# Four-layer graph network: edge messages, window sums, MLP and layer norm

A Trainium2 kernel in raw Bass, and a series of changes to it. Each change is traced through the code, then its result is given.

The edges are cut into 28 chunks of 3712, and VectorE ranks 23 of each chunk's 29 edge columns by source block while GpSimd scatters 20-word records into `records` by indirect DMA. SP reads the sorted records back into `slots`; VectorE and TensorE turn them into one-hot picks and bf16 stacks, which ScalarE stores for the later layers. For each batch of four tiles TensorE forms the messages in PSUM, ScalarE or VectorE applies the relu, and TensorE sums them by target into a window that VectorE adds to `z_cols`. Each layer then runs an MLP, a layer norm and a residual update in five groups and rewrites the node table. Counting semaphores order the engines, and `Chain` makes an engine wait for its own last instruction.

## The inputs

The reference program's inputs, by name, type and shape:

~~~text
x: float32 [3125, 128]
src: int32 [103125]
dst: int32 [103125]
edge_attr_16: float32 [103125, 16]
L0_gnn_We: float32 [16, 128]
L0_gnn_be: float32 [128]
L0_gnn_W1: float32 [4, 128, 128]
L0_gnn_b1: float32 [4, 128]
L0_gnn_W2: float32 [4, 128, 128]
L0_gnn_b2: float32 [4, 128]
L0_gnn_ln_g: float32 [4, 128]
L0_gnn_ln_b: float32 [4, 128]
~~~

## The kernel

This version passes the check below. Parts that the changes do not touch are left out, as marked.

~~~python
import concourse.bass as bass
from concourse import mybir
from contextlib import ExitStack
F32 = mybir.dt.float32
BF16 = mybir.dt.bfloat16
FP8 = mybir.dt.float8e4
U8 = mybir.dt.uint8
I32 = mybir.dt.int32
ALU = mybir.AluOpType
ACT = mybir.ActivationFunctionType
AX = mybir.AxisListType
NODES, HID = 3125, 128
EDGES, FEATS = 103125, 16
LAYERS = 4
EPS = 1e-5
P = 128
NB = 125
BLOCKS = NODES // NB
BPG = 5
GROUPS = BLOCKS // BPG
GN = NB * BPG
GF = BPG * HID
GA, GB = 3 * NB, 2 * NB
EPP = 29
CE = P * EPP
CHUNKS = -(-EDGES // CE)
TAIL0 = EDGES - CE
OVERLAP = (CHUNKS - 1) * CE - TAIL0
DIRECT = 6
SORTED = EPP - DIRECT
SPARE = 1
FILLED = BLOCKS + SPARE
FETCHED = SPARE + DIRECT
TILES = FILLED + DIRECT
SLOTS = P * TILES
SORT_SLOTS = P * FILLED
ROWS = SORT_SLOTS + P * SORTED
REC = 20
TB = 4
BATCHES = -(-TILES // TB)
ACT_BATCHES = BLOCKS // TB
RING = 4
FIRST_PART = 17
AHEAD = 2
WIN = 128
ZW = NODES + WIN
WINDOWS = -(-NODES // WIN)
PAIRS = CHUNKS // 2
STACK = 6 * FEATS
NO_BLOCK, NOWHERE = 31.0, -1.0e6
# ... lines 51 to 53 left out
    def __init__(self, eng, sem):
        self.eng, self.sem, self.base, self.n = eng, sem, 0, 0
    def at(self, base):
        self.base, self.n = base, 0
    def __call__(self, ins):
        self.n += 1
        ins.then_inc(self.sem, 1)
        self.eng.wait_ge(self.sem, self.base + self.n)
def gnn_kernel(nc, x, src, dst, attr, we, be, w1, b1, w2, b2, ln_g, ln_b, out):
    ctx = ExitStack()
    with ctx:
        def sb(name, shape, dt=F32):
            return ctx.enter_context(nc.sbuf_tensor(name, shape, dt))
        def sem(name):
            return ctx.enter_context(nc.semaphore(name))
        table = nc.dram_tensor("table", (NODES, HID), F32, kind="Internal").ap()
        records = nc.dram_tensor("records", (CHUNKS * ROWS, REC), F32, kind="Internal").ap()
        stacks = nc.dram_tensor("stacks", (CHUNKS, STACK, SLOTS), BF16, kind="Internal").ap()
        picks = nc.dram_tensor("picks", (CHUNKS, NB, BLOCKS * P), U8, kind="Internal").ap()
# ... lines 73 to 104 left out
        EC = CHUNKS * EPP
# ... lines 106 to 172 left out
        psum = ctx.enter_context(nc.psum_tensor("psum", [P, 8 * 512], F32))
# ... lines 174 to 177 left out
        s_const = sem("consts_made")
        s_zero = sem("zeros_made")
        s_ends = sem("ends_loaded")
        s_x = sem("x_loaded")
        s_we = sem("we_loaded")
        s_par = sem("params_loaded")
        s_cleared = sem("records_cleared")
        s_prep = sem("prep_steps")
        s_prep_pe = sem("prep_products")
        s_masked = sem("overlap_masked")
        s_attr = [sem(f"attr_loaded{n}") for n in range(2)]
        s_rank = sem("rank_steps")
        s_tot = sem("totals_ready")
# ... lines 191 to 219 left out
        s_z2p = sem("update_summed")
        s_upd = sem("update_steps")
        s_var = sem("variance_ready")
        s_std = sem("deviation_ready")
        s_scale = sem("scale_ready")
        s_norm = sem("normalized")
        s_h = sem("h_ready")
        s_tab = sem("table_rows_ready")
        s_parts = sem("parts_ready")
        s_part1 = sem("part_1_ready")
        s_part2 = sem("part_2_ready")
        s_rest = sem("rest_ready")
        s_htr = sem("h_transposed")
# ... lines 233 to 254 left out
        def blocks(ap):
            return ap.rearrange("p (b f) -> p b f", b=BPG)
        def apart(eng):
            eng.sem_inc(s_apart, 1)
        def flat_free(a):
            return a[:, :, :].rearrange("p b t -> p (b t)")
        def flat(a):
            return a.rearrange("(o n) -> o n", o=1)
        def attr_of(k):
            if isinstance(k, int) and k == CHUNKS - 1:
                a = attr[TAIL0:EDGES, :]
            else:
                a = attr[bass.ds(k * CE, CE), :]
            return a.rearrange("(p t) f -> p t f", t=EPP)
        blk = ctx.enter_context(nc.Block())
        @blk.sync
        def _(sp):
            for rows, e in ((dst_i, dst), (src_i, src)):
                last = (CHUNKS - 1) * EPP
                sp.dma_start(rows[:, 0:last].rearrange("p (k t) -> p k t", t=EPP),
                             e[0:(CHUNKS - 1) * CE].rearrange("(k p t) -> p k t", p=P, t=EPP)).then_inc(s_ends, 16)
                sp.dma_start(rows[:, last:EC], e[TAIL0:EDGES].rearrange("(p t) -> p t", t=EPP)).then_inc(s_ends, 16)
            for n in range(2):
                sp.dma_start(rec[n][:, :, 0:FEATS], attr_of(n)).then_inc(s_attr[n], 16)
            for c in range(GROUPS):
                sp.dma_start(blocks(x_rows[:, c, :]), x_view[c]).then_inc(s_x, 16)
            sp.dma_start(be_all[:, :], flat(be).to_broadcast((NB, HID))).then_inc(s_x, 16)
            sp.dma_start(we_f[:, :], we).then_inc(s_we, 16)
            for n in range(STACK // FEATS):
                sp.dma_start(we_rows[n * FEATS:(n + 1) * FEATS, 0, :], we).then_inc(s_we, 16)
            sp.wait_ge(s_zero, 1)
            sp.dma_start(rec_view[:, 0:SORT_SLOTS, :].rearrange("k (p j) w -> p k (j w)", p=P),
                         zeros[:, :].unsqueeze(1).to_broadcast((P, CHUNKS, FILLED * REC))).then_inc(s_cleared, 16)
            sp.dma_start(w12[:, :].rearrange("p (l n) -> p l n", l=LAYERS)[:, :, 0:HID], w1.rearrange("l k n -> k l n")).then_inc(s_par, 16)
            sp.dma_start(w12[:, :].rearrange("p (l n) -> p l n", l=LAYERS)[:, :, HID:2 * HID], w2.rearrange("l k n -> k l n")).then_inc(s_par, 16)
            with nc.allow_non_contiguous_dma(reason="512 biases, once"):
                sp.dma_start(b1_cols[:, :], b1.rearrange("l n -> n l")).then_inc(s_par, 16)
            sp.dma_start(b2_rows[:, :], b2.rearrange("(o l) n -> o (l n)", o=1).to_broadcast((3, LAYERS * HID))).then_inc(s_par, 16)
            for rows, par in ((g_all, ln_g), (b_all, ln_b)):
                sp.dma_start(rows[:, :], par.rearrange("(o l) n -> o (l n)", o=1).to_broadcast((NB, LAYERS * HID))).then_inc(s_par, 16)
            def store_table(first):
                for c in range(GROUPS):
                    sp.wait_ge(s_tab, first + c + 1)
                    sp.dma_start(table_view[c], blocks(tab_rows[:, c, :])).then_inc(s_table, 16)
            store_table(0)
            def read_slots(k, s, use):
                sp.wait_ge(s_slotfree, k + 1)
                sp.wait_ge(s_attr[s], use * 16)
                sp.wait_ge(s_row, k + 1)
                sp.dma_start(slots[:, FILLED:TILES, :], rec[s][:, SORTED:EPP, :]).then_inc(s_slot, 16)
                sp.wait_ge(s_scat[s], use * (16 * SORTED))
                sp.dma_start(slots[:, 0:FILLED, :].rearrange("p j w -> p (j w)"),
                             rec_view[bass.ds(k, 1), 0:SORT_SLOTS, :].rearrange("o (p j) w -> p (o j w)", p=P)).then_inc(s_slot, 16)
            with sp.Fori(0, PAIRS - 2) as i:
                for s in range(2):
# ... lines 310 to 321 left out
            def load_chunk(l, k, s):
                sp.wait_ge(s_sum, ((l + 1) * CHUNKS + k - 1) * BATCHES)
                sp.dma_start(stack_now[s][:, :], stacks[bass.ds(k, 1)].rearrange("o a b -> (o a) b")).then_inc(s_str[s], 16)
                sp.dma_start(pick_now[s][:, :].bitcast(U8), picks[bass.ds(k, 1)].rearrange("o a b -> (o a) b")).then_inc(s_str[s], 16)
# ... lines 326 to 340 left out
            for c in range(GROUPS):
                sp.wait_ge(s_norm, LAYERS * GROUPS + c + 1)
                sp.dma_start(out_view[c], blocks(x_rows[:, c, :])).then_inc(s_out, 16)
            sp.wait_ge(s_table, 16 * GROUPS * (LAYERS + 1))
            sp.wait_ge(s_out, 16 * GROUPS)
        @blk.gpsimd
        def _(pool):
            G = nc.gpsimd
            G.memset(zeros[:, :], 0.0).then_inc(s_zero, 1)
            G.iota(iota_i[:, :], pattern=[[1, P]], base=0, channel_multiplier=0)
            G.iota(part_i[:, :], pattern=[[0, 1]], base=0, channel_multiplier=1)
# ... lines 352 to 354 left out
            G.memset(ones[:, :], 1.0).then_inc(s_const, 1)
            pool.wait_ge(s_const, 1)
            G.affine_select(out=ident[:, :], in_=ident[:, :], compare_op=ALU.not_equal, fill=1.0,
                            base=0, pattern=[[-1, P]], channel_multiplier=1)
            G.affine_select(out=before_f[:, :], in_=ones[:, :], compare_op=ALU.is_gt, fill=0.0,
                            base=0, pattern=[[1, P]], channel_multiplier=-1).then_inc(s_const, 1)
            last = slice((CHUNKS - 1) * EPP, EC)
            def mask(ap, fill):
                return G.affine_select(out=ap, in_=ap, compare_op=ALU.is_ge, fill=fill,
                                       base=-OVERLAP, pattern=[[1, EPP]], channel_multiplier=EPP)
            pool.wait_ge(s_masked, 1)
            mask(meta[:, last, 1], 0.0)
            mask(dst_f[:, last], NOWHERE).then_inc(s_masked, 1)
            pool.wait_ge(s_masked, 3)
            mask(block_f[:, last], NO_BLOCK).then_inc(s_masked, 1)
            pool.wait_ge(s_cleared, 16)
            def scatter_records(s, tiles):
                for t in tiles:
                    G.indirect_dma_start(out=records, out_offset=bass.IndirectOffsetOnAxis(ap=row_i[s][:, t:t + 1], axis=0),
                                         in_=rec[s][:, t, :], in_offset=None).then_inc(s_scat[s], 16)
            def records_there(k, s, use):
                pool.wait_ge(s_attr[s], use * 16)
                pool.wait_ge(s_row, k + 1)
                apart(pool)
            def scatter_and_gather(k, s, use, use_before):
                records_there(k, s, use)
                scatter_records(s, range(0, FIRST_PART))
                pool.wait_ge(s_table, 16 * GROUPS)
                gather_spare(1 - s, use_before)
                scatter_records(s, range(FIRST_PART, SORTED))
            def gather_spare(s, use):
                pool.wait_ge(s_staged[s], use)
                apart(pool)
                for t in range(FETCHED):
                    G.indirect_dma_start(out=gath[s][:, t * HID:(t + 1) * HID], out_offset=None, in_=table,
                                         in_offset=bass.IndirectOffsetOnAxis(ap=spare_now[s][:, t:t + 1], axis=0),
                                         ).then_inc(s_gath[s], 16)
            records_there(0, 0, 1)
            scatter_records(0, range(SORTED))
            with pool.Fori(0, PAIRS - 1) as i:
                scatter_and_gather(i * 2 + 1, 1, i + 1, i + 1)
                scatter_and_gather(i * 2 + 2, 0, i + 2, i + 1)
            scatter_and_gather(CHUNKS - 1, 1, PAIRS, PAIRS)
            gather_spare(1, PAIRS)
            pool.wait_ge(s_flag, 1)
            flag = pool.value_load(flag_i[0:1, 0:1])
            with pool.Fori(0, LAYERS) as l:
                with pool.If(0 < flag):
                    with pool.Fori(0, EC) as n:
                        pool.wait_ge(s_gtile, l * EC + n + 1)
                        apart(pool)
                        G.indirect_dma_start(out=g_rows, out_offset=None, in_=table,
                                             in_offset=bass.IndirectOffsetOnAxis(ap=g_src[:, 0:1], axis=0)).then_inc(s_ggath, 16)
                n = (l + 1) * GROUPS
                for c in range(GROUPS + 2):
                    if c < GROUPS:
                        pool.wait_ge(s_h, n + c - GROUPS + 1)
                        G.tensor_tensor(out=tab_rows[:, c, :], in0=h_rows[:, c, :], in1=be_wide[:, :], op=ALU.add).then_inc(s_tab, 1)
                    if 1 <= c <= GROUPS:
                        cols = slice((c - 1) * GF, c * GF)
                        pool.wait_ge(s_parts, n + max(c - 2, 0))
                        pool.wait_ge(s_part1, n - GROUPS + c)
                        G.tensor_tensor(out=rest[c % 2][:, :], in0=tab_rows[:, c - 1, :], in1=parts[:, 0, cols], op=ALU.subtract).then_inc(s_rest, 1)
                    if c >= 2:
                        cols = slice((c - 2) * GF, (c - 1) * GF)
                        pool.wait_ge(s_part2, n - GROUPS + c - 1)
                        G.tensor_tensor(out=parts[:, 2, cols], in0=rest[(c - 1) % 2][:, :], in1=parts[:, 1, cols], op=ALU.subtract).then_inc(s_parts, 1)
                with pool.If(l < LAYERS - 1):
                    pool.wait_ge(s_table, (l + 2) * (16 * GROUPS))
                    apart(pool)
                    with pool.Fori(0, PAIRS) as i:
                        for s in range(2):
                            gather_spare(s, (l + 1) * PAIRS + i + 1)
        def start_sums(act, c, count):
            act.wait_ge(s_htr, count)
            nc.scalar.copy(z_cols[:, c * GN:(c + 1) * GN].rearrange("p (b n) -> p b n", b=BPG),
                           blocks(p_tr[:, 0:GF])[:, :, 0:NB]).then_inc(s_zc, 1)
        @blk.scalar
        def _(act):
            S = nc.scalar
            for c in range(GROUPS):
                start_sums(act, c, c + 1)
            def relu_batches(c, last_step):
                for b in range(ACT_BATCHES):
                    act.wait_ge(s_sc, c * BATCHES + b + 1)
                    act.wait_ge(s_sum, c * BATCHES + b + 1)
                    S.activation(msg[b % RING][:, :], bank(b % RING), ACT.Relu).then_inc(s_act, 1)
                    if b == 1:
                        last_step()
            def save_chunk(k, s):
                for b in range(4):
                    act.wait_ge(s_strp, k * 4 + b + 1)
                    lo, hi = b * 8, min(b * 8 + 8, TILES)
                    S.copy(stack_now[s][:, lo * P:hi * P], bank(2 + b % 2).bitcast(BF16)[0:STACK, 0:(hi - lo) * P]).then_inc(s_stc, 1)
                act.wait_ge(s_stc, (k + 1) * 4)
                act.dma_start(stacks[bass.ds(k, 1)].rearrange("o a b -> (o a) b"), stack_now[s][:, :]).then_inc(s_saved, 16)
                act.wait_ge(s_pick, (k + 1) * 7)
                act.dma_start(picks[bass.ds(k, 1)].rearrange("o a b -> (o a) b"), pick_now[s][:, :].bitcast(U8)).then_inc(s_saved, 16)
            with act.Fori(0, PAIRS) as i:
                for s in range(2):
                    k = i * 2 + s
                    save_chunk(k, s)
                    relu_batches(k, lambda: None)
                    act.wait_ge(s_saved, (k + 1) * 32)
                    act.sem_inc(s_savefree, 1)
            act.wait_ge(s_flag, 1)
            act.wait_ge(s_par, 16 * 6)
            def stage(k, s):
                S.copy(spare_now[s][:, :], spare_src[:, bass.ds(k * FETCHED, FETCHED)]).then_inc(s_staged[s], 1)
            def deviation(c, count):
                act.wait_ge(s_var, count)
                S.activation(std[c % 2][:, :], mv[c % 2][:, :, 1], ACT.Sqrt, bias=eps[:, 0:1]).then_inc(s_std, 1)
            def normalize(c, count, z, to):
                act.wait_ge(s_scale, count)
                for b in range(BPG):
                    row = slice(b * HID, (b + 1) * HID)
                    last = S.activation(to[:, row], z[:, row], ACT.Identity, bias=shift[c % 2][:, b:b + 1], scale=rstd[c % 2][:, b:b + 1])
                last.then_inc(s_norm, 1)
# ... lines 473 to 508 left out
                            def next_rows():
                                act.wait_ge(s_left, c * 2 + 1)
                                apart(act)
                                stage(k + 1, 1 - s)
# ... lines 513 to 518 left out
        def _(dve):
            V = nc.vector
            TT = V.tensor_tensor
# ... lines 522 to 535 left out
            V.tensor_copy(iota_f[:, :], iota_i[:, :])
            V.tensor_copy(part_f[:, :], part_i[:, :])
            V.tensor_copy(base_f[:, :], tmp_i[:, :])
            V.tensor_copy(ident_b[:, :], ident[:, :])
            V.tensor_copy(lost_f[:, :], lost_i[:, :])
            prep(V.tensor_copy(before[:, :], before_f[:, :]))
            dve.wait_ge(s_ends, 64)
            prep(V.tensor_copy(dst_f[:, :], dst_i[:, :]))
            by_chunk = lambda a: a.rearrange("p (k t) -> p k t", t=EPP)
            V.tensor_reduce(ends[:, 0, :], by_chunk(dst_f[:, :]), axis=AX.X, op=ALU.min)
            prep(V.tensor_reduce(ends[:, 1, :], by_chunk(dst_f[:, :]), axis=AX.X, op=ALU.max))
            dve.wait_ge(s_prep_pe, 1)
            V.tensor_reduce(span[:, 0:1], bank(0)[0:CHUNKS, 0:P], axis=AX.X, op=ALU.min)
            prep(V.tensor_reduce(span[:, 1:2], bank(0)[0:CHUNKS, P:2 * P], axis=AX.X, op=ALU.max))
            prep(TT(out=span[:, 2:3], in0=span[:, 1:2], in1=span[:, 0:1], op=ALU.subtract))
            dve.wait_ge(s_prep_pe, 2)
            V.tensor_copy(first_i[:, :], bank(1)[0:1, 0:CHUNKS])
            prep(V.tensor_copy(first_row[:, :], bank(1)[0:1, 0:2 * CHUNKS]))
            dve.wait_ge(s_prep_pe, 3)
            prep(V.tensor_copy(first_all[:, :], bank(0)[:, 0:CHUNKS]))
            V.memset(meta[:, :, 3], 0.0)
            prep(V.scalar_tensor_tensor(out=meta[:, :, 1].rearrange("p (k t) -> p k t", t=EPP), in0=by_chunk(dst_f[:, :]), scalar=1.0,
                                        in1=first_all[:, :].unsqueeze(2).to_broadcast((P, CHUNKS, EPP)), op0=ALU.add, op1=ALU.subtract))
            dve.sem_inc(s_masked, 1)
            prep(V.tensor_copy(tmp_a[:, :], src_i[:, :]))
            prep(V.tensor_scalar(tmp_i[:, :], tmp_a[:, :], 1.0 / NB, 0.5 / NB - 0.5, ALU.mult, ALU.add))
            prep(V.tensor_copy(block_f[:, :], tmp_i[:, :]))
            prep(V.scalar_tensor_tensor(out=tmp_a[:, :], in0=block_f[:, :], scalar=-float(NB), in1=tmp_a[:, :], op0=ALU.mult, op1=ALU.add))
            prep(V.tensor_scalar(tmp_b[:, :], tmp_a[:, :], 0.0, None, ALU.is_lt))
            prep(V.scalar_tensor_tensor(out=tmp_b[:, :], in0=tmp_a[:, :], scalar=float(NB), in1=tmp_b[:, :], op0=ALU.is_ge, op1=ALU.subtract))
            TT(out=block_f[:, :], in0=block_f[:, :], in1=tmp_b[:, :], op=ALU.add)
            prep(V.scalar_tensor_tensor(out=tmp_a[:, :], in0=tmp_b[:, :], scalar=-float(NB), in1=tmp_a[:, :], op0=ALU.mult, op1=ALU.add))
            dve.wait_ge(s_masked, 2)
            V.tensor_copy(meta[:, :, 2].bitcast(I32), src_i[:, :])
            V.tensor_scalar(meta[:, :, 0], tmp_a[:, :], 1.0, None, ALU.add).then_inc(s_masked, 1)
            dve.wait_ge(s_masked, 4)
            OWN_STEPS, RANK_STEPS = 2, 15
            rank = Chain(dve, s_rank)
            def rank_own(k):
                rank.at(k * RANK_STEPS)
                rank(TT(out=own[:, :, :], in0=block_all[:, bass.ds(k * EPP, SORTED)].unsqueeze(1).to_broadcast((P, BLOCKS, SORTED)),
                        in1=iota_f[:, 0:BLOCKS].unsqueeze(2).to_broadcast((P, BLOCKS, SORTED)), op=ALU.is_equal))
                rank(V.tensor_tensor_scan(flat_free(run), flat_free(goes_on), flat_free(own), 0.0, ALU.mult, ALU.add))
                dve.sem_inc(s_tot, 1)
            def rank_blocks(k):
                rank.at(k * RANK_STEPS + OWN_STEPS)
                dve.wait_ge(s_pre, 2 * k + 1)
                rank(TT(out=rank_w[:, :, :], in0=run[:, :, :], in1=p_before[0][:, 0:BLOCKS].unsqueeze(2).to_broadcast((P, BLOCKS, SORTED)), op=ALU.add))
                rank(TT(out=rank_w[:, :, :], in0=rank_w[:, :, :], in1=own[:, :, :], op=ALU.mult))
            def rank_over(k):
                rank(V.tensor_reduce(rank1[:, :], rank_w[:, :, :].rearrange("p b t -> p t b"), axis=AX.X, op=ALU.add))
                rank(V.tensor_scalar(over[:, :], rank1[:, :], float(P + 1), None, ALU.is_ge))
                rank(V.tensor_tensor_scan(over_run[:, :], ones[:, 0:SORTED], over[:, :], 0.0, ALU.mult, ALU.add))
                dve.sem_inc(s_tot, 1)
            def rank_rows(k, s):
                edges = bass.ds(k * EPP, SORTED)
                dve.wait_ge(s_pre, 2 * k + 2)
                V.tensor_scalar(tile_f[:, :], block_f[:, edges], -1.0, float(BLOCKS), ALU.mult, ALU.add)
                rank(V.scalar_tensor_tensor(out=rr[:, :], in0=over_run[:, :], scalar=p_before[1][:, 0:1], in1=rank1[:, :], op0=ALU.add, op1=ALU.subtract))
                TT(out=tile_f[:, :], in0=tile_f[:, :], in1=over[:, :], op=ALU.mult)
                rank(TT(out=rr[:, :], in0=rr[:, :], in1=over[:, :], op=ALU.mult))
                TT(out=tile_f[:, :], in0=tile_f[:, :], in1=block_f[:, edges], op=ALU.add)
                rank(TT(out=rr[:, :], in0=rr[:, :], in1=rank1[:, :], op=ALU.add))
                TT(out=most[:, :], in0=most[:, :], in1=rr[:, :], op=ALU.max)
                V.tensor_scalar(bad_f[:, :], rr[:, :], float(P + 1), None, ALU.is_ge)
                rank(V.scalar_tensor_tensor(out=row_f[:, :], in0=rr[:, :], scalar=float(FILLED), in1=tile_f[:, :], op0=ALU.mult, op1=ALU.add))
                V.scalar_tensor_tensor(out=bad_f[:, :], in0=rank1[:, :], scalar=1.0, in1=bad_f[:, :], op0=ALU.is_lt, op1=ALU.add)
                rank(V.tensor_scalar(up[:, :], row_f[:, :], -1.0, float(SORT_SLOTS + FILLED), ALU.mult, ALU.add))
                V.tensor_scalar(row_f[:, :], row_f[:, :], -float(FILLED), None, ALU.add)
                rank(TT(out=up[:, :], in0=up[:, :], in1=lost_f[:, :], op=ALU.add))
                rank(TT(out=up[:, :], in0=up[:, :], in1=bad_f[:, :], op=ALU.mult))
                rank(TT(out=row_f[:, :], in0=row_f[:, :], in1=up[:, :], op=ALU.add))
                V.tensor_copy(rec[s][:, :, FEATS:REC].bitcast(I32), meta[:, bass.ds(k * EPP, EPP), :].bitcast(I32))
                TT(out=row_i[s][:, :], in0=row_f[:, :], in1=base_f[:, edges], op=ALU.add).then_inc(s_row, 1)
                assert rank.n == RANK_STEPS - OWN_STEPS
            UNPACK_STEPS = 4
            unp = Chain(dve, s_unp)
            def unpack_chunk(k, s):
                unp.at(k * UNPACK_STEPS)
                stack = lambda n, m=1: stack_rows[:, :, n * FEATS:(n + m) * FEATS]
                feat = slots[:, :, 0:FEATS]
                dve.wait_ge(s_savefree, k + 1)
                dve.wait_ge(s_slot, (k + 1) * 32)
                apart(dve)
                V.tensor_copy(local_b[:, :], slots[:, 0:BLOCKS, FEATS]).then_inc(s_local, 1)
                V.tensor_copy(spare_now[s][:, :], slots[:, BLOCKS:TILES, FEATS + 2].bitcast(I32)).then_inc(s_staged[s], 1)
                unp(V.tensor_copy(stack(0), feat))
                unp(TT(out=a_left[:, :, :], in0=feat, in1=stack(0), op=ALU.subtract))
                V.tensor_copy(stack(1), stack(0))
                V.tensor_copy(stack(2), stack(0))
                unp(V.tensor_copy(stack(3), a_left[:, :, :]))
                V.tensor_copy(stack(4), stack(3))
                unp(TT(out=stack(5), in0=a_left[:, :, :], in1=stack(3), op=ALU.subtract))
                dve.sem_inc(s_stackrows, 1)
                V.tensor_copy(targets[:, bass.ds(k * TILES, TILES)], slots[:, :, FEATS + 1])
                V.tensor_copy(spare_src[:, bass.ds(k * FETCHED, FETCHED)], slots[:, BLOCKS:TILES, FEATS + 2].bitcast(I32)).then_inc(s_slotfree, 1)
                for b in range(7):
                    lo, hi = b * 4 * P, min(b * 4 + 4, BLOCKS) * P
                    dve.wait_ge(s_bc, k * 7 + b + 1)
                    apart(dve)
                    V.tensor_scalar(pick_now[s][:, lo:hi], bank(4 + b % 2)[0:NB, 0:hi - lo], part1[0:NB, 0:1], None, ALU.is_equal,
                                    saturate=False).then_inc(s_pick, 1)
                assert unp.n == UNPACK_STEPS
            V.tensor_scalar(iota1[:, :], iota_f[:, :], 1.0, None, ALU.add)
            prep(V.tensor_scalar(part1[:, :], part_f[:, :], 1.0, None, ALU.add))
            for k in range(2):
                rank_own(k)
                rank_blocks(k)
                rank_over(k)
                rank_rows(k, k)
            dve.wait_ge(s_we, 16 * (1 + STACK // FEATS))
            wr = we_rows
            prep(V.tensor_copy(we_stack[:, :], wr[:, 0, :]))
            prep(V.tensor_copy(wr[:, 1, :], we_stack[:, :]))
            prep(TT(out=wr[:, 3, :], in0=wr[:, 0, :], in1=wr[:, 1, :], op=ALU.subtract))
            prep(V.tensor_copy(we_stack[:, :], wr[:, 3, :]))
            prep(V.tensor_copy(wr[:, 2, :], we_stack[:, :]))
# ... lines 653 to 663 left out
            prep(V.scalar_tensor_tensor(out=wr[:, 0, :], in0=wr[:, 2, :], scalar=part_sel[:, 1:2], in1=wr[:, 0, :], op0=ALU.mult, op1=ALU.add))
            prep(V.scalar_tensor_tensor(out=we_stack[:, :], in0=wr[:, 3, :], scalar=part_sel[:, 2:3], in1=wr[:, 0, :], op0=ALU.mult, op1=ALU.add))
            dve.wait_ge(s_x, 16 * (GROUPS + 1))
            prep(V.tensor_copy(be_wide[:, :].rearrange("p (b f) -> p b f", b=BPG), be_all[:, :].unsqueeze(1).to_broadcast((NB, BPG, HID))))
            for c in range(GROUPS):
                cols = slice(c * GF, (c + 1) * GF)
                V.tensor_copy(h_rows[:, c, :], x_rows[:, c, :])
                TT(out=tab_rows[:, c, :], in0=x_rows[:, c, :], in1=be_wide[:, :], op=ALU.add).then_inc(s_tab, 1)
                dve.wait_ge(s_tab, c + 1)
                prep(V.tensor_copy(parts[:, 0, cols], tab_rows[:, c, :]))
                prep(TT(out=zn[1], in0=tab_rows[:, c, :], in1=parts[:, 0, cols], op=ALU.subtract))
                prep(V.tensor_copy(parts[:, 1, cols], zn[1]))
                TT(out=parts[:, 2, cols], in0=zn[1], in1=parts[:, 1, cols], op=ALU.subtract).then_inc(s_parts, 1)
                dve.wait_ge(s_parts, c + 1)
            def one_hot(k, c, b):
                n = min(TB, TILES - b * TB)
                dve.wait_ge(s_sc, c * BATCHES + b + 1)
                TT(out=hot[b % RING][:, 0:n, :], in0=iota1[:, :].unsqueeze(1).to_broadcast((P, n, WIN)),
                   in1=targets[:, bass.ds(k * TILES + b * TB, n)].unsqueeze(2).to_broadcast((P, n, WIN)),
                   op=ALU.is_equal).then_inc(s_hot, 1)
            def fetched(s, c, b, use):
                n = min(TB, TILES - b * TB)
                own_cols = HID * (BLOCKS - b * TB) if b == ACT_BATCHES else 0
                at = HID * (b * TB - BLOCKS) + own_cols
                dve.wait_ge(s_gath[s], use * (16 * FETCHED))
                dve.wait_ge(s_sum, c * BATCHES + b + 1)
                m = msg[b % RING]
                if own_cols:
                    V.tensor_scalar(m[:, 0:own_cols], bank(b % RING)[:, 0:own_cols], 0.0, None, ALU.max)
                TT(out=m[:, own_cols:n * HID], in0=bank(b % RING)[:, own_cols:n * HID],
                   in1=gath[s][:, at:at + n * HID - own_cols], op=ALU.add).then_inc(s_leftstep, 1)
                dve.wait_ge(s_leftstep, c * 2 + (b - ACT_BATCHES + 1))
                V.tensor_scalar(m[:, own_cols:n * HID], m[:, own_cols:n * HID], 0.0, None, ALU.max).then_inc(s_left, 1)
            def add_window(s, c, node):
                dve.wait_ge(s_sc, (c + 1) * BATCHES + RING)
                TT(out=z_cols[:, bass.ds(node, WIN)], in0=z_cols[:, bass.ds(node, WIN)], in1=p_win[s][:, 0:WIN],
                   op=ALU.add).then_inc(s_added, 1)
                dve.wait_ge(s_added, c + 3)
                apart(dve)
            def first_node(k):
                return dve.value_load(first_i[0:1, bass.ds(k, 1)], min_val=0, max_val=NODES - 1)
            def edge_chunk(k, s, c, use):
                for b in range(1, BATCHES):
                    if b == 4:
                        node = first_node(k)
                    one_hot(k, c, b)
                    if b >= ACT_BATCHES:
                        fetched(s, c, b, use)
                one_hot(k + 1, c + 1, 0)
                add_window(s, c, node)
            left, high = tmp_a[0:3, 0:LAYERS * HID], tmp_b[0:3, 0:LAYERS * HID]
            V.memset(ones_b[:, :], 1.0)
            for n in range(3):
                V.tensor_scalar(part_is[:, n:n + 1], part_f[0:3, :], float(n), None, ALU.is_equal)
            dve.wait_ge(s_par, 16 * 6)
            prep(V.tensor_copy(b2_parts[:, :], b2_rows[:, :]))
            prep(V.tensor_copy(high, b2_parts[:, :]))
            prep(TT(out=left, in0=b2_rows[:, :], in1=high, op=ALU.subtract))
            V.tensor_scalar(b2_rows[:, :], high, part_is[:, 0:1], None, ALU.mult)
            prep(V.tensor_copy(b2_parts[:, :], left))
            prep(V.tensor_copy(high, b2_parts[:, :]))
            prep(TT(out=left, in0=left, in1=high, op=ALU.subtract))
            prep(V.scalar_tensor_tensor(out=b2_rows[:, :], in0=high, scalar=part_is[:, 1:2], in1=b2_rows[:, :], op0=ALU.mult, op1=ALU.add))
            prep(V.scalar_tensor_tensor(out=b2_parts[:, :], in0=left, scalar=part_is[:, 2:3], in1=b2_rows[:, :], op0=ALU.mult, op1=ALU.add))
            dve.wait_ge(s_zc, GROUPS)
            rank_own(2)
            with dve.Fori(0, PAIRS - 1) as i:
                for s in range(2):
                    k = i * 2 + s
                    unpack_chunk(k, s)
                    one_hot(k, k, 0)
                    rank_blocks(k + 2)
# ... lines 736 to 746 left out
                    add_window(s, k, node)
            for s in range(2):
                k = CHUNKS - 2 + s
                node = first_node(k)
                unpack_chunk(k, s)
                for b in range(BATCHES):
                    one_hot(k, k, b)
                    if b >= ACT_BATCHES:
                        fetched(s, k, b, PAIRS)
                add_window(s, k, node)
            V.tensor_copy(targets[:, CHUNKS * TILES:], targets[:, 0:TB]).then_inc(s_again, 1)
            dve.wait_ge(s_again, 1)
            one_hot(0, CHUNKS, 0)
# ... lines 760 to 772 left out
            UPD_STEPS = 4
            def by_layer(ap, l):
                return ap[:, bass.ds(l * HID, HID)].unsqueeze(1).to_broadcast((NB, BPG, HID))
            def statistics(z, c):
                for b in range(BPG):
                    last = V.bn_stats(stats[:, b, :], z[:, b * HID:(b + 1) * HID])
                upd(last)
                apart(dve)
                for b in range(BPG):
                    last = V.bn_aggr(mv[c % 2][:, b, :], stats[:, b, :])
                last.then_inc(s_var, 1)
            def scale(c, count):
                dve.wait_ge(s_std, count)
                upd(V.reciprocal(rstd[c % 2][:, :], std[c % 2][:, :]))
                V.scalar_tensor_tensor(out=shift[c % 2][:, :], in0=mv[c % 2][:, :, 0], scalar=-1.0, in1=rstd[c % 2][:, :],
                                       op0=ALU.mult, op1=ALU.mult).then_inc(s_scale, 1)
            with dve.Fori(0, LAYERS) as l:
                with dve.If(0 < flag):
# ... lines 791 to 795 left out
                    with dve.Fori(0, CHUNKS) as k:
                        dve.wait_ge(s_gattr, (l * CHUNKS + k + 1) * 16)
                        apart(dve)
                        with dve.Fori(0, EPP) as t:
# ... lines 800 to 803 left out
                            V.tensor_copy(g_dst[:, :], dst_f[:, bass.ds(at, 1)])
                            V.tensor_copy(g_src[:, :], src_i[:, bass.ds(at, 1)]).then_inc(s_gtile, 1)
                            dve.wait_ge(s_gtr, n + 1)
                            V.tensor_copy(g_cols[:, :], bank(0)[0:FEATS, 0:P]).then_inc(s_gcols, 1)
# ... lines 808 to 811 left out
                            with dve.Fori(0, WINDOWS) as w:
                                m = n * WINDOWS + w
                                V.tensor_scalar(g_hot, iota_f[:, :], g_dst[:, 0:1], None, ALU.is_equal).then_inc(s_ghot, 1)
                                dve.wait_ge(s_gwin, m + 1)
                                V.tensor_scalar(g_dst[:, :], g_dst[:, :], -float(WIN), None, ALU.add)
# ... lines 817 to 821 left out
                n = l * GROUPS
                upd.at(n * UPD_STEPS)
                for c in range(GROUPS + 1):
                    if c < GROUPS:
                        dve.wait_ge(s_z2p, n + c + 1)
                        statistics(p_z2[c % 2][0:NB, 0:GF], c)
                    if c:
                        z = zn[(c - 1) % 2]
                        dve.wait_ge(s_norm, n + c)
                        upd(TT(out=blocks(z), in0=blocks(z), in1=by_layer(g_all, l), op=ALU.mult))
                        upd(TT(out=blocks(z), in0=blocks(z), in1=by_layer(b_all, l), op=ALU.add))
                        V.scalar_tensor_tensor(out=h_rows[:, c - 1, :], in0=z, scalar=0.0, in1=h_rows[:, c - 1, :],
                                               op0=ALU.max, op1=ALU.add).then_inc(s_h, 1)
                    if c < GROUPS:
                        scale(c, n + c + 1)
                assert upd.n == GROUPS * UPD_STEPS
                with dve.If(l < LAYERS - 1):
                    dve.wait_ge(s_zc, (l + 2) * GROUPS)
                    apart(dve)
                    with dve.Fori(0, PAIRS) as i:
# ... lines 842 to 854 left out
        def _(pe):
            T = nc.tensor
            def transpose_h(rows):
                for b in range(BPG):
                    last = T.transpose(p_tr[:, b * HID:b * HID + NB], rows[:, b * HID:(b + 1) * HID], ident[0:NB, 0:NB])
                last.then_inc(s_htr, 1)
            pe.wait_ge(s_const, 2)
            pe.wait_ge(s_prep, 3)
            T.transpose(bank(0)[0:CHUNKS, 0:P], ends[:, 0, :], ident[:, :])
            T.transpose(bank(0)[0:CHUNKS, P:2 * P], ends[:, 1, :], ident[:, :]).then_inc(s_prep_pe, 1)
            pe.wait_ge(s_prep, 5)
            T.transpose(bank(1)[0:1, 0:CHUNKS], span[:, 0:1], ident[0:CHUNKS, 0:CHUNKS])
            T.transpose(bank(1)[0:1, CHUNKS:2 * CHUNKS], span[:, 2:3], ident[0:CHUNKS, 0:CHUNKS]).then_inc(s_prep_pe, 1)
            pe.wait_ge(s_prep, 6)
            T.matmul(bank(0)[:, 0:CHUNKS], ones[0:1, :], first_row[0:1, 0:CHUNKS], start=True, stop=True).then_inc(s_prep_pe, 1)
            pe.wait_ge(s_x, 16 * (GROUPS + 1))
            for c in range(GROUPS):
                if c:
                    pe.wait_ge(s_zc, c)
                transpose_h(x_rows[:, c, :])
            pe.wait_ge(s_prep, 7)
            def blocks_before(k):
                pe.wait_ge(s_tot, 2 * k + 1)
                T.matmul(p_before[0][:, 0:BLOCKS], before[:, :], run[:, :, SORTED - 1], start=True, stop=True).then_inc(s_pre, 1)
            def over_before(k):
                pe.wait_ge(s_tot, 2 * k + 2)
                T.matmul(p_before[1][:, 0:1], before[:, :], over_run[:, SORTED - 1:SORTED], start=True, stop=True).then_inc(s_pre, 1)
            def unpack_products(k):
                pe.wait_ge(s_local, k + 1)
                for b in range(7):
                    if b >= 2:
                        pe.wait_ge(s_pick, k * 7 + b - 1)
                    for j in range(b * 4, min(b * 4 + 4, BLOCKS)):
                        last = T.matmul(bank(4 + b % 2)[:, (j % 4) * P:(j % 4 + 1) * P], local_b[:, j:j + 1].to_broadcast((P, P)),
                                        ident_b[:, :], start=True, stop=True)
                    last.then_inc(s_bc, 1)
                pe.wait_ge(s_stackrows, k + 1)
                for b in range(4):
                    if b >= 2:
                        pe.wait_ge(s_stc, k * 4 + b - 1)
                    for j in range(b * 8, min(b * 8 + 8, TILES)):
                        last = T.transpose(bank(2 + b % 2).bitcast(BF16)[0:STACK, (j % 8) * P:(j % 8 + 1) * P],
                                           stack_rows[:, j, :], ident_b[:, :])
                    last.then_inc(s_strp, 1)
            pe.sem_inc(s_sc, RING)
            def sums(b, s, parts_base):
# ... lines 901 to 903 left out
                for j in range(b * TB, min((b + 1) * TB, TILES)):
# ... lines 905 to 909 left out
                    last = T.matmul(to, stack_now[s][:, j * P:(j + 1) * P], we_stack[:, :], start=(j >= BLOCKS), stop=True)
                last.then_inc(s_sum, 1)
            def scatter(b, s, c):
                pe.wait_ge(s_hot, c * BATCHES + b + 1)
                if b < ACT_BATCHES:
                    pe.wait_ge(s_act, c * ACT_BATCHES + b + 1)
                else:
                    pe.wait_ge(s_left, c * 2 + (b - ACT_BATCHES) + 2)
                for j in range(b * TB, min((b + 1) * TB, TILES)):
                    m = j - b * TB
                    last = T.matmul(p_win[s][:, 0:WIN], msg[b % RING][:, m * HID:(m + 1) * HID], hot[b % RING][:, m, :],
                                    start=(j == 0), stop=(j == TILES - 1))
                last.then_inc(s_sc, 1)
            def edge_chunk(s, c, parts_base=None, next_loaded=None):
                for b in range(BATCHES):
# ... lines 925 to 928 left out
                            pe.wait_ge(s_str[1 - s], next_loaded)
                            apart(pe)
                        sums(b + AHEAD - BATCHES, 1 - s, None)
                    if b == 0:
                        pe.wait_ge(s_added, c + 1)
                    scatter(b, s, c)
            pe.wait_ge(s_zc, GROUPS)
            for k in range(2):
                blocks_before(k)
                over_before(k)
            pe.wait_ge(s_parts, GROUPS)
            def sort_and_edge_chunk(k, s, ranked):
                if ranked is not None:
                    blocks_before(ranked)
                unpack_products(k)
                pe.wait_ge(s_stc, (k + 1) * 4)
                pe.wait_ge(s_pick, (k + 1) * 7)
                apart(pe)
                if ranked is not None:
                    over_before(ranked)
                for b in range(AHEAD):
                    sums(b, s, None)
                edge_chunk(s, k)
# ... lines 952 to 980 left out
                def hidden(c):
                    T.matmul(p_hid[:, 0:GA], w_now[:, 0:HID], z_cols[:, c * GN:c * GN + GA], start=True, stop=True)
                    T.matmul(p_hid[:, 512:512 + GB], w_now[:, 0:HID], z_cols[:, c * GN + GA:(c + 1) * GN],
                             start=True, stop=True).then_inc(s_hidp, 1)
                def new_h(c):
                    pe.wait_ge(s_h, l * GROUPS + c + 1)
                    pe.wait_ge(s_zc, (l + 1) * GROUPS + c)
                    transpose_h(h_rows[:, c, :])
# ... lines 989 to 1022 left out
_INS = ["x", "src", "dst", "edge_attr_16", "L0_gnn_We", "L0_gnn_be", "L0_gnn_W1", "L0_gnn_b1", "L0_gnn_W2", "L0_gnn_b2",
        "L0_gnn_ln_g", "L0_gnn_ln_b"]
def kernel(**inputs):
# ... lines 1026 to 1031 left out
    for name in _INS:
        a = _np.ascontiguousarray(inputs[name])
        arrays[f"in_{name}"] = a
        args.append(nc.dram_tensor(f"in_{name}", a.shape, _mybir.dt.from_np(a.dtype), kind="ExternalInput").ap())
    args.append(nc.dram_tensor("out", (NODES, HID), F32, kind="ExternalOutput").ap())
# ... lines 1037 to 1040 left out
~~~

## The check

Each version is built for the chip and then run in the instruction-level simulator with its race detector on. The run must end, and the outputs must be finite and agree with the reference within bounds. A version can fail by a data race (a PSUM bank conflict among them), a semaphore race, a deadlock, NaN or inf, wrong values, a read of memory that it has not written, or a refusal by the build. The simulator fills memory that was never written with NaN and refuses most reads of bytes that still belong to an earlier tile.

## Change 1, to the kernel above

~~~diff
--- before.py
+++ after.py
@@ -181,7 +181,7 @@
         s_x = sem("x_loaded")
         s_we = sem("we_loaded")
         s_par = sem("params_loaded")
-        s_cleared = sem("records_cleared")
+        s_cleared = [sem(f"records_cleared{n}") for n in range(2)]
         s_prep = sem("prep_steps")
         s_prep_pe = sem("prep_products")
         s_masked = sem("overlap_masked")
@@ -283,8 +283,9 @@
             for n in range(STACK // FEATS):
                 sp.dma_start(we_rows[n * FEATS:(n + 1) * FEATS, 0, :], we).then_inc(s_we, 16)
             sp.wait_ge(s_zero, 1)
-            sp.dma_start(rec_view[:, 0:SORT_SLOTS, :].rearrange("k (p j) w -> p k (j w)", p=P),
-                         zeros[:, :].unsqueeze(1).to_broadcast((P, CHUNKS, FILLED * REC))).then_inc(s_cleared, 16)
+            for n, (lo, hi) in enumerate(((0, 2), (2, CHUNKS))):
+                sp.dma_start(rec_view[lo:hi, 0:SORT_SLOTS, :].rearrange("k (p j) w -> p k (j w)", p=P),
+                             zeros[:, :].unsqueeze(1).to_broadcast((P, hi - lo, FILLED * REC))).then_inc(s_cleared[n], 16)
             sp.dma_start(w12[:, :].rearrange("p (l n) -> p l n", l=LAYERS)[:, :, 0:HID], w1.rearrange("l k n -> k l n")).then_inc(s_par, 16)
             sp.dma_start(w12[:, :].rearrange("p (l n) -> p l n", l=LAYERS)[:, :, HID:2 * HID], w2.rearrange("l k n -> k l n")).then_inc(s_par, 16)
             with nc.allow_non_contiguous_dma(reason="512 biases, once"):
@@ -365,9 +366,7 @@
             pool.wait_ge(s_masked, 1)
             mask(meta[:, last, 1], 0.0)
             mask(dst_f[:, last], NOWHERE).then_inc(s_masked, 1)
-            pool.wait_ge(s_masked, 3)
-            mask(block_f[:, last], NO_BLOCK).then_inc(s_masked, 1)
-            pool.wait_ge(s_cleared, 16)
+            pool.wait_ge(s_cleared[0], 16)
             def scatter_records(s, tiles):
                 for t in tiles:
                     G.indirect_dma_start(out=records, out_offset=bass.IndirectOffsetOnAxis(ap=row_i[s][:, t:t + 1], axis=0),
@@ -391,6 +390,9 @@
                                          ).then_inc(s_gath[s], 16)
             records_there(0, 0, 1)
             scatter_records(0, range(SORTED))
+            pool.wait_ge(s_masked, 3)
+            mask(block_f[:, last], NO_BLOCK).then_inc(s_masked, 1)
+            pool.wait_ge(s_cleared[1], 16)
             with pool.Fori(0, PAIRS - 1) as i:
                 scatter_and_gather(i * 2 + 1, 1, i + 1, i + 1)
                 scatter_and_gather(i * 2 + 2, 0, i + 2, i + 1)
@@ -539,6 +541,7 @@
             V.tensor_copy(ident_b[:, :], ident[:, :])
             V.tensor_copy(lost_f[:, :], lost_i[:, :])
             prep(V.tensor_copy(before[:, :], before_f[:, :]))
+            V.memset(meta[:, :, 3], 0.0)
             dve.wait_ge(s_ends, 64)
             prep(V.tensor_copy(dst_f[:, :], dst_i[:, :]))
             by_chunk = lambda a: a.rearrange("p (k t) -> p k t", t=EPP)
@@ -553,22 +556,22 @@
             prep(V.tensor_copy(first_row[:, :], bank(1)[0:1, 0:2 * CHUNKS]))
             dve.wait_ge(s_prep_pe, 3)
             prep(V.tensor_copy(first_all[:, :], bank(0)[:, 0:CHUNKS]))
-            V.memset(meta[:, :, 3], 0.0)
             prep(V.scalar_tensor_tensor(out=meta[:, :, 1].rearrange("p (k t) -> p k t", t=EPP), in0=by_chunk(dst_f[:, :]), scalar=1.0,
                                         in1=first_all[:, :].unsqueeze(2).to_broadcast((P, CHUNKS, EPP)), op0=ALU.add, op1=ALU.subtract))
             dve.sem_inc(s_masked, 1)
-            prep(V.tensor_copy(tmp_a[:, :], src_i[:, :]))
-            prep(V.tensor_scalar(tmp_i[:, :], tmp_a[:, :], 1.0 / NB, 0.5 / NB - 0.5, ALU.mult, ALU.add))
-            prep(V.tensor_copy(block_f[:, :], tmp_i[:, :]))
-            prep(V.scalar_tensor_tensor(out=tmp_a[:, :], in0=block_f[:, :], scalar=-float(NB), in1=tmp_a[:, :], op0=ALU.mult, op1=ALU.add))
-            prep(V.tensor_scalar(tmp_b[:, :], tmp_a[:, :], 0.0, None, ALU.is_lt))
-            prep(V.scalar_tensor_tensor(out=tmp_b[:, :], in0=tmp_a[:, :], scalar=float(NB), in1=tmp_b[:, :], op0=ALU.is_ge, op1=ALU.subtract))
-            TT(out=block_f[:, :], in0=block_f[:, :], in1=tmp_b[:, :], op=ALU.add)
-            prep(V.scalar_tensor_tensor(out=tmp_a[:, :], in0=tmp_b[:, :], scalar=-float(NB), in1=tmp_a[:, :], op0=ALU.mult, op1=ALU.add))
-            dve.wait_ge(s_masked, 2)
-            V.tensor_copy(meta[:, :, 2].bitcast(I32), src_i[:, :])
-            V.tensor_scalar(meta[:, :, 0], tmp_a[:, :], 1.0, None, ALU.add).then_inc(s_masked, 1)
-            dve.wait_ge(s_masked, 4)
+            def sources(e):
+                a, b, block = tmp_a[:, e], tmp_b[:, e], block_f[:, e]
+                V.tensor_copy(meta[:, e, 2].bitcast(I32), src_i[:, e])
+                prep(V.tensor_copy(a, src_i[:, e]))
+                prep(V.tensor_scalar(tmp_i[:, e], a, 1.0 / NB, 0.5 / NB - 0.5, ALU.mult, ALU.add))
+                prep(V.tensor_copy(block, tmp_i[:, e]))
+                prep(V.scalar_tensor_tensor(out=a, in0=block, scalar=-float(NB), in1=a, op0=ALU.mult, op1=ALU.add))
+                prep(V.tensor_scalar(b, a, 0.0, None, ALU.is_lt))
+                prep(V.scalar_tensor_tensor(out=b, in0=a, scalar=float(NB), in1=b, op0=ALU.is_ge, op1=ALU.subtract))
+                prep(TT(out=block, in0=block, in1=b, op=ALU.add))
+                prep(V.scalar_tensor_tensor(out=a, in0=b, scalar=-float(NB), in1=a, op0=ALU.mult, op1=ALU.add))
+                prep(V.tensor_scalar(meta[:, e, 0], a, 1.0, None, ALU.add))
+            sources(slice(0, 2 * EPP))
             OWN_STEPS, RANK_STEPS = 2, 15
             rank = Chain(dve, s_rank)
             def rank_own(k):
@@ -643,6 +646,8 @@
                 rank_blocks(k)
                 rank_over(k)
                 rank_rows(k, k)
+            sources(slice(2 * EPP, EC))
+            dve.sem_inc(s_masked, 1)
             dve.wait_ge(s_we, 16 * (1 + STACK // FEATS))
             wr = we_rows
             prep(V.tensor_copy(we_stack[:, :], wr[:, 0, :]))
@@ -726,6 +731,7 @@
             prep(V.scalar_tensor_tensor(out=b2_rows[:, :], in0=high, scalar=part_is[:, 1:2], in1=b2_rows[:, :], op0=ALU.mult, op1=ALU.add))
             prep(V.scalar_tensor_tensor(out=b2_parts[:, :], in0=left, scalar=part_is[:, 2:3], in1=b2_rows[:, :], op0=ALU.mult, op1=ALU.add))
             dve.wait_ge(s_zc, GROUPS)
+            dve.wait_ge(s_masked, 4)
             rank_own(2)
             with dve.Fori(0, PAIRS - 1) as i:
                 for s in range(2):
~~~

The change splits the clearing of `records` into two DMAs with their own semaphores, computes source columns for the first two chunks ahead of the rest through `sources`, and moves the last-chunk `block_f` mask behind the first scatter. Two things are to be checked: whether each scatter into `records` follows the clearing of its rows, and whether the `s_masked` counts order every write of `block_f` before `rank_own(2)`.

The two DMAs divide `rec_view[lo:hi, 0:SORT_SLOTS, :]` into chunks 0 and 1, counted on `s_cleared[0]`, and chunks 2 to 27, counted on `s_cleared[1]`. The Trainium skill's page "DMA: Bandwidth & Descriptors" says that only the full 16 means that all data has landed. GpSimd passes `pool.wait_ge(s_cleared[0], 16)` before it scatters chunk 0, and `pool.wait_ge(s_cleared[1], 16)` before the loop that scatters chunks 1 to 26 and the call for 27. Each scatter follows the clearing of its rows.

`s_masked` gets one increment from VectorE after column 1 of `meta`, one with `mask(dst_f[:, last], NOWHERE)`, one from VectorE after `sources(slice(2 * EPP, EC))`, and one with `mask(block_f[:, last], NO_BLOCK)`. GpSimd's wait for 3 needs the first three, so columns 58 to 811 of `block_f` are written before the mask changes 783 to 811. The mask's own increment makes 4, and `dve.wait_ge(s_masked, 4)` stands directly before `rank_own(2)`. Rankings 0 and 1 read columns below 58 only. All writes of `block_f` come first. The dropped wait for 2 stood before writes of words 0 and 2 of `meta`, which the mask of word 1 does not touch.

Verdict: it passes the check.

Result: the version passed the check.

## Change 2, on top of change 1

~~~diff
--- before.py
+++ after.py
@@ -541,7 +541,6 @@
             V.tensor_copy(ident_b[:, :], ident[:, :])
             V.tensor_copy(lost_f[:, :], lost_i[:, :])
             prep(V.tensor_copy(before[:, :], before_f[:, :]))
-            V.memset(meta[:, :, 3], 0.0)
             dve.wait_ge(s_ends, 64)
             prep(V.tensor_copy(dst_f[:, :], dst_i[:, :]))
             by_chunk = lambda a: a.rearrange("p (k t) -> p k t", t=EPP)
~~~

The change removes `V.memset(meta[:, :, 3], 0.0)` from its place before the wait on `s_ends`. Two things are to be checked: whether every word of `meta` that `rank_rows` copies into `rec` has been written by then, and whether the last column of each row scattered into `records` and read back into `slots` holds defined data.

Each entry of `meta` has four words. Word 1 is written by the `scalar_tensor_tensor` after `first_all`; `sources` writes word 2 from `src_i` and word 0 from `tmp_a`. In the version it starts from, word 3 is written by `V.memset(meta[:, :, 3], 0.0)`, the line taken out here. `rank_rows` for chunk 0 then copies `meta[:, bass.ds(k * EPP, EPP), :]`, which is 29 entries of four words, into `rec[s][:, :, FEATS:REC]`. On every partition 29 of the 116 words it reads were never written. GpSimd's earlier `mask(meta[:, last, 1], 0.0)` reads word 1 only, so the copy is the first to touch the hole, and the check refuses it.

The same word would go on as word 19 of each record that `scatter_records` sends, and come back in `slots`. There `unpack_chunk` takes words 0 to 15 as `feat` and words `FEATS`, `FEATS + 1` and `FEATS + 2`, never word 19. A chip would carry leftover bits in a padding word, without harm to the result. The rule broken is the simulator's: a read of unwritten memory.

Verdict: it reads memory that it has not written, or goes out of bounds.

Result: the version read memory that it had not written, or went out of bounds.

~~~text
RuntimeError: Attempt to read data for sbuf tensor meta (id: 45) accessed memory that's partially uninitialized
~~~

## Change 3, on top of change 1

~~~diff
--- before.py
+++ after.py
@@ -648,6 +648,7 @@
                 rank_rows(k, k)
             sources(slice(2 * EPP, EC))
             dve.sem_inc(s_masked, 1)
+            dve.wait_ge(s_masked, 4)
             dve.wait_ge(s_we, 16 * (1 + STACK // FEATS))
             wr = we_rows
             prep(V.tensor_copy(we_stack[:, :], wr[:, 0, :]))
~~~

The change adds a VectorE wait for `s_masked` to reach 4 directly after the `sem_inc` that follows the second `sources` call, and keeps the later wait for the same count. Two things are to be checked: whether GpSimd can reach its `block_f` mask without anything VectorE issues after the new wait, and whether the increments of `s_masked` due by then total 4.

Before its mask GpSimd waits for `s_cleared[0]` at 16, `s_attr[0]` at 16, `s_row` at 1 and `s_masked` at 3. The first two come from SP, which needs only GpSimd's own `s_zero` ahead of the clearing. `s_row` comes from `rank_rows(0, 0)`, which VectorE issued before the second `sources`; its `s_pre` counts come from TensorE, whose waits up to there are on `s_x`, on ScalarE's `s_zc`, on early `prep` counts, on GpSimd's early `s_const` and on `s_tot`. The 23 indirect DMAs of `scatter_records(0, range(SORTED))` are started without a wait for their landing. Nothing in this line needs VectorE beyond the new wait.

VectorE adds 1 to `s_masked` after word 1 of `meta` and 1 directly before the new wait. GpSimd adds 1 with `mask(dst_f[:, last], NOWHERE)`, which gives the 3 that its own wait asks for. It then adds 1 with `mask(block_f[:, last], NO_BLOCK)`, and the total is 4. The new wait is met, and the later one before `rank_own(2)` asks for the same count, which has not fallen.

Verdict: it passes the check.

Result: the version passed the check.
